# A change to a kernel

A Trainium2 kernel in raw Bass. Each change is traced through the code before it is run; then its result is given, and at the end why.

## The inputs

From the reference program:

~~~python
kernel_name = 'mk_decoder_postln_d1_seqx_r8_d5aff5'
~~~

The reference program's inputs, by name, type and shape:

~~~text
x: float32 [64, 64, 256]
ctx_2048: float32 [64, 64, 256]
mask_1xSxS2_ff0: float32 [1, 64, 64]
L0_attn_qkv: float32 [256, 768]
L0_attn_o_proj: float32 [256, 256]
L0_attn_gamma: float32 [256]
L0_attn_beta: float32 [256]
L0_xattn_Wq: float32 [256, 2048]
L0_xattn_bq: float32 [2048]
L0_xattn_Wk: float32 [256, 512]
L0_xattn_bk: float32 [512]
L0_xattn_Wv: float32 [256, 512]
L0_xattn_bv: float32 [512]
L0_xattn_Wo: float32 [2048, 256]
L0_xattn_qn_w: float32 [128]
L0_xattn_kn_w: float32 [128]
L0_ffn_gate_w: float32 [64, 256]
L0_ffn_gu_w: float32 [64, 128, 256]
L0_ffn_dp_w: float32 [64, 256, 64]
L0_ffn_sh_gate_w: float32 [64, 256]
L0_ffn_sh_up_w: float32 [64, 256]
L0_ffn_sh_down_w: float32 [256, 64]
L0_ffn_sh_gate1_w: float32 [1, 256]
~~~

## The kernel

This version passes the check below. Parts that the changes do not touch are left out, as marked.

~~~python
from collections import namedtuple
from contextlib import ExitStack
import concourse.bass as bass
from concourse import mybir
F32 = mybir.dt.float32
F32R = mybir.dt.float32r
BF16 = mybir.dt.bfloat16
I32 = mybir.dt.int32
U32 = mybir.dt.uint32
ALU = mybir.AluOpType
ACT = mybir.ActivationFunctionType
AX = mybir.AxisListType
P = 128
B, S, D = 64, 64, 256
C = D // P
N = B * S
TILES = N // P
HEADS, KV, HD = 16, 4, 128
PAIRS = HEADS // 2
QW, KW = HEADS * HD, KV * HD
EXPERTS, INNER, TOP_K = 64, 64, 8
# ... lines 22 to 24 left out
XW = 272
# ... lines 26 to 47 left out
HI, LO = 0, 1
PASSES = ((HI, HI), (LO, HI), (HI, LO))
def decoder(nc, x, ctx, mask, qkv, o_proj, gamma, beta, wq, bq, wk, bk, wv, bv, wo, qn_w, kn_w, router, gate_up,
# ... lines 51 to 61 left out
    count = kept.enter_context(nc.sbuf_tensor("count", [P, EXPERTS], F32))
    jump = kept.enter_context(nc.sbuf_tensor("jump", [P, EXPERTS], F32))
    w8 = kept.enter_context(nc.sbuf_tensor("w8", [P, TILES, TOP_K], F32))
    weights = {name: kept.enter_context(nc.semaphore(name)) for name in ("gu_in", "dp_in", "tables_in")}
    scattered = [kept.enter_context(nc.semaphore(f"scattered{n}")) for n in range(2)]
    xrow = [kept.enter_context(nc.sbuf_tensor(f"xrow{n}", [P, XW], F32)) for n in range(2)]
# ... lines 68 to 74 left out
    attention_phase(nc, attention, x, ctx, mask, qkv, o_proj, gamma, beta, wq, bq, wk, bk, wv, bv, wo, qn_w, kn_w,
                    router, x1_d, slot_d, row_d, meta_d, place_d, first_d, bound_d, count, jump, gate_up, down, gu, dp,
                    places, rows, slot_of, weights, scattered, xrow)
# ... lines 78 to 81 left out
    expert_phase(nc, expert, combine, out, slot_d, row_d, meta_d, y_d, shared_d, place_d, first_d, bound_d, count, jump, w8, gu, dp,
                 places, rows, slot_of, weights, scattered, down)
    kept.close()
Tile = namedtuple("Tile", "n slot uses")
def wait_alone(eng, signal, count, held):
    eng.wait_ge(signal, count)
# ... lines 88 to 97 left out
ctx_loaded ctx_hi ctx_lo k_projected v2_projected k_biased v2_copied v2_biased k_squared k_sumsq k_var k_rstd
k_normed k_transposed kt_copied q_projected q_biased q_squared q_sumsq q_var q_rstd q_normed_a q_normed_b q_transposed
qt_copied scored cross_masked cross_max cross_shifted cross_exp cross_sum cross_recip cross_probs cross_pt
cross_pt_copied cross_out ot_hi ot_lo cross_proj h2_done h2_stats h2_moments h2_var h2_rstd x2_normed x2_transposed
x2t_copied routed logits_copied top8 top_removed top_mask top_bias route_exp shared_exp route_kept route_sum
# ... lines 103 to 106 left out
token_named ranked placed counted slots_kept slots_sorted meta_stored row_stored0 row_stored1
""".split()
def attention_phase(nc, sig, x, ctx, mask, qkv, o_proj, gamma, beta, wq, bq, wk, bk, wv, bv, wo, qn_w, kn_w, router,
                    x1_d, slot_d, row_d, meta_d, place_d, first_d, bound_d, count, jump, gate_up, down, gu, dp,
                    places, rows, slot_of, weights, scattered, xrow):
    with ExitStack() as stack:
        def sb(name, shape, dt=F32):
            return stack.enter_context(nc.sbuf_tensor(name, shape, dt))
        wq_w = [sb(f"wq_w{n}", [P, C, QW], F32R) for n in (HI, LO)]
        wkv_w = [sb(f"wkv_w{n}", [P, C, 2 * KW], F32R) for n in (HI, LO)]
# ... lines 117 to 120 left out
        q_work = sb("q_work", [P, 2 * QW])
        bq_b = sb("bq_b", [P, QW])
        bkv_b = sb("bkv_b", [P, 2 * KW])
# ... lines 124 to 132 left out
        x1t = [sb(f"x1t{n}", [P, C, P], F32R) for n in (HI, LO)]
        ctx_in = sb("ctx_in", [P, C, P])
        ctxt = [sb(f"ctxt{n}", [P, C, P], F32R) for n in (HI, LO)]
        k2 = sb("k2", [P, KV, HD])
        v2_new = sb("v2_new", [P, KW])
        k2s = sb("k2s", [P, KV, HD])
        with nc.sbuf_tensor("wo_stage", [P, HEADS * D], F32) as wo_stage:
# ... lines 140 to 142 left out
        router_w = sb("router_w", [P, C, EXPERTS + 1])
# ... lines 144 to 171 left out
        q2 = q_work[:, 0:QW].rearrange("p (h d) -> p h d", d=HD)
        q2s = q_work[:, QW:2 * QW].rearrange("p (h d) -> p h d", d=HD)
# ... lines 174 to 176 left out
        kv_stage = stage_b[:, 0:C * 2 * KW]
        qkv_stage = stage_b[:, C * 2 * KW:C * (2 * KW + 3 * D)]
# ... lines 179 to 190 left out
        x2t = sb("x2t", [P, C, P])
        logits = sb("logits", [P, EXPERTS + 1])
        top = sb("top", [P, TOP_K])
        rest = sb("rest", [P, EXPERTS])
        chosen = sb("chosen", [P, EXPERTS], BF16)
        ranks = sb("ranks", [P, EXPERTS])
        before = sb("before", [P, P], BF16)
        ones = sb("ones", [P, P], BF16)
        starts = sb("starts", [P, EXPERTS])
        ends = sb("ends", [P, EXPERTS])
        beyond = sb("beyond", [P, EXPERTS])
        extra = sb("extra", [P, EXPERTS])
        pages = sb("pages", [P, EXPERTS])
        pages_i = [sb(f"pages_i{n}", [P, EXPERTS], I32) for n in range(2)]
        scan = [sb(f"page_scan{n}", [P, 2 * EXPERTS]) for n in range(2)]
        top_neg = sb("top_neg", [P, 1])
        rexp = sb("rexp", [P, EXPERTS])
        rkept = sb("rkept", [P, EXPERTS])
        rsum = sb("rsum", [P, 1])
        rrec = sb("rrec", [P, 1])
        meta = sb("meta", [P, 2 * EXPERTS])
        which = sb("which", [P, 3])
        bounds = sb("bounds", [P, 3, 3])
        whole_small = sb("whole_small", [P, 2, 3, 2], I32)
        sh_e = sb("sh_e", [P, 1])
        sh_p = sb("sh_p", [P, 1])
        def bank(name, n):
# ... lines 218 to 223 stand in the diff
            if tile is not None:
                stage(tile.n, *which)
        def at_slot(tile, stage, *which):
            if tile is not None:
                stage(tile, *which)
        def flat(a):
            return a.rearrange("p a b -> p (a b)")
        half = HEADS // 2
        SMALL = 9
        LAG = 5
        FIRST = LAG + 1
        TABLES = 8
        def pipeline(eng, step, until=TILES, ahead=None, middle=None):
            def peeled(i):
                step(*(Tile(i - k, (i - k) % 2, (i - k) // 2) if 0 <= i - k < TILES else None
                       for k in range(LAG + 1)))
            for i in range(FIRST):
                if ahead:
# ... lines 242 to 253 left out
            for i in range(until, TILES + LAG):
# ... lines 255 to 257 left out
        def _(sp):
# ... lines 259 to 274 left out
            def store_row(tile):
                t, slot, uses = tile
# ... lines 277 to 280 left out
                sp.dma_start(row_d[bass.ts(t, P), :], xrow[slot][:, :])\
                    .then_inc(sig[f"row_stored{slot}"], 16)
# ... lines 283 to 286 left out
            def load_down():
                sp.wait_ge(sig["qk_projected"], TILES)
                sp.wait_ge(sig["v_projected"], TILES)
                sp.wait_ge(sig["q_projected"], 4 * TILES)
                sp.wait_ge(sig["k_projected"], TILES)
                sp.wait_ge(sig["v2_projected"], TILES)
# ... lines 293 to 304 left out
            def load_most_gate_up():
                sp.wait_ge(sig["q_transposed"], 2 * TILES)
                sp.wait_ge(sig["k_transposed"], TILES)
                sp.wait_ge(sig["v2_biased"], TILES)
                load_gate_up(0, 8)
            def load_last_gate_up():
                sp.wait_ge(sig["cross_proj"], TILES)
                load_gate_up(8, GROUPS)
            def more(t):
                return t is not None and not (isinstance(t, int) and t + 1 >= TILES)
# ... lines 315 to 317 left out
            def clear(t):
                if isinstance(t, int) and t < FAR_FROM:
# ... lines 320 to 322 left out
                elif pages_left:
# ... lines 324 to 329 left out
            def step(a, b, c, d, e, f):
# ... lines 331 to 338 left out
                if c is not None and isinstance(c.n, int) and c.n == TILES - 1:
                    load_down()
                if d is not None and isinstance(d.n, int) and d.n == TILES - 1:
                    load_most_gate_up()
                if e is not None and isinstance(e.n, int) and e.n == TILES - 1:
# ... lines 344 to 351 left out
            sp.dma_start(kv_parts[:, :, 0:KW], split3(wk)).then_inc(sig["wkv_loaded"], 16)
            sp.dma_start(kv_parts[:, :, KW:2 * KW], split3(wv)).then_inc(sig["wkv_loaded"], 16)
            sp.dma_start(ctx_in[:, :, :], ctx[:, :, 0:P]).then_inc(sig["ctx_loaded"], 16)
            def ahead(i):
                if i == 1:
                    sp.dma_start(q_work[:, :].rearrange("p (c n) -> p c n", c=C), split3(wq))\
# ... lines 358 to 361 left out
            pipeline(sp, step, TILES - 2, ahead, middle=all_pages_sent)
# ... lines 363 to 374 left out
            sp.wait_ge(sig["meta_stored"], 16 * TILES)
            for slot in range(2):
                sp.wait_ge(sig[f"row_stored{slot}"], 16 * (TILES // 2))
        @block.gpsimd
        def _(pool):
            nc.gpsimd.memset(minus_half[:, :], -0.5).then_inc(sig["constants"], 1)
            for slot in range(2):
                nc.gpsimd.memset(xrow[slot][:, :], 0.0).then_inc(sig["rows_cleared"], 1)
            nc.gpsimd.memset(zeros[:, :], 0.0).then_inc(sig["rows_cleared"], 1)
            nc.gpsimd.memset(ones[:, :], 1.0).then_inc(sig["tables_made"], 1)
            nc.gpsimd.memset(p1t[:, :], 1.0).then_inc(sig["order_made"], 1)
            nc.gpsimd.iota(count[:, :], [[REGION, EXPERTS]], base=1, channel_multiplier=0,
# ... lines 387 to 394 left out
            for slot in range(2):
                nc.gpsimd.iota(xrow[slot][:, TOK:TOK + 1], [[0, 1]], base=COLS * P * (slot - 2), channel_multiplier=COLS,
# ... lines 397 to 403 left out
            nc.gpsimd.tensor_copy(before[:, :], p1t[:, :]).then_inc(sig["tables_made"], 1)
# ... lines 405 to 418 left out
            def ahead(i):
                if i == 1:
                    pool.wait_ge(sig["wkv_hi"], 1)
                    nc.gpsimd.tensor_tensor(flat(wkv_w[LO][:, :, :]), kv_stage,
                                            flat(wkv_w[HI][:, :, :]).bitcast(F32), ALU.subtract)\
# ... lines 424 to 433 left out
            def scale_x(t):
# ... lines 435 to 437 left out
                nc.gpsimd.tensor_tensor(x_n[:, :], x_g[:, :], beta_b[:, :], ALU.add).then_inc(sig["x_normed"], 1)
# ... lines 439 to 443 left out
            def square_keys(t):
                pool.wait_ge(sig["k_biased"], t + 1)
                nc.gpsimd.tensor_tensor(k2s[:, :, :], k2[:, :, :], k2[:, :, :], ALU.mult).then_inc(sig["k_squared"], 1)
# ... lines 447 to 451 left out
            def scale_keys(t):
                pool.wait_ge(sig["k_rstd"], t + 1)
                nc.gpsimd.tensor_tensor(k2s[:, :, :], k2[:, :, :], k2_rs[:, :].unsqueeze(2).to_broadcast([P, KV, HD]),
                                        ALU.mult).then_inc(sig["k_normed"], 1)
            def bias_values(t):
                if isinstance(t, int) and t == 0:
                    pool.wait_ge(sig["small_loaded"], 16 * SMALL)
                pool.wait_ge(sig["v2_copied"], t + 1)
                pool.wait_ge(sig["cross_out"], 2 * t)
                nc.gpsimd.tensor_tensor(flat(v2[:, :, :]), v2_new[:, :], bkv_b[:, KW:2 * KW], ALU.add)\
                    .then_inc(sig["v2_biased"], 1)
            def scatter(tile, k):
                t, slot, uses = tile
                if k == 0:
                    if isinstance(t, int) and t == 0:
# ... lines 467 to 469 left out
                nc.gpsimd.indirect_dma_start(
                    out=slot_d[:, :],
                    out_offset=bass.IndirectOffsetOnAxis(ap=xrow[slot][:, SLOT8 + k:SLOT8 + k + 1].bitcast(U32), axis=0),
                    in_=xrow[slot][:, :], in_offset=None, bounds_check=SLOT_ROWS - 1, oob_is_err=False)\
                    .then_inc(scattered[slot], 16)
# ... lines 475 to 494 left out
        def _(pe):
            def transpose_in(target, source):
                for c in range(C):
                    last = nc.tensor.transpose(target[:, c * P:(c + 1) * P], source[:, c * P:(c + 1) * P],
                                               identity[:, :])
                return last
            def product(target, left, right):
                for n, (a, b) in enumerate(PASSES):
                    for c in range(C):
                        last = nc.tensor.matmul(target, left[a][:, c, :], right(b, c), start=(n == 0 and c == 0),
                                                stop=(n == len(PASSES) - 1 and c == C - 1))
                return last
# ... lines 507 to 510 left out
            def self_project(t):
                if isinstance(t, int) and t == 0:
                    pe.wait_ge(sig["qkv_lo"], 1)
                pe.wait_ge(sig["xn_lo"], t + 1)
                product(bank_a[:, 1, :], xnt, lambda b, c: qkv_w[b][:, c, 0:2 * D]).then_inc(sig["qk_projected"], 1)
                product(bank_a[:, 0, 0:D], xnt, lambda b, c: qkv_w[b][:, c, 2 * D:3 * D])\
                    .then_inc(sig["v_projected"], 1)
            def self_transpose(t):
                pe.wait_ge(sig["qk_copied"], t + 1)
                pe.wait_ge(sig["v_copied"], t + 1)
                for c in range(2 * C):
                    last = nc.tensor.transpose(bank_a[:, 0, c * P:(c + 1) * P], qk[:, c * P:(c + 1) * P],
                                               identity[:, :])
                last.then_inc(sig["qk_transposed"], 1)
            def self_score(t):
                pe.wait_ge(sig["qkt_copied"], t + 1)
                for c in range(C):
                    last = nc.tensor.matmul(bank_a[:, 1, 0:P], qkt[:, c, :], qkt[:, C + c, :], start=(c == 0),
                                            stop=(c == C - 1))
                last.then_inc(sig["self_scored"], 1)
            def self_probs_transpose(t):
                pe.wait_ge(sig["self_probs"], t + 1)
                pe.wait_ge(sig["x1_lo"], t)
                nc.tensor.transpose(bank_b[:, 0, 0:P], p1n[:, :], identity[:, :]).then_inc(sig["self_pt"], 1)
            def self_attend(t):
                pe.wait_ge(sig["self_pt_copied"], t + 1)
                for c in range(C):
                    last = nc.tensor.matmul(bank_b[:, 0, c * P:(c + 1) * P], v[:, c * P:(c + 1) * P], p1t[:, :],
                                            start=True, stop=True)
                last.then_inc(sig["self_out"], 1)
            def self_output(t):
                if isinstance(t, int) and t == 0:
                    pe.wait_ge(sig["small_loaded"], 16 * SMALL)
                pe.wait_ge(sig["self_ot"], t + 1)
                for c in range(C):
                    last = nc.tensor.matmul(bank_b[:, 0, 0:D], o1t[:, c, :], o_w[:, c, :], start=(c == 0),
                                            stop=(c == C - 1))
                last.then_inc(sig["self_proj"], 1)
            def x1_transpose(t):
                pe.wait_ge(sig["x1_normed"], t + 1)
                transpose_in(bank_b[:, 0, :], x1).then_inc(sig["x1_transposed"], 1)
            def query_project(t, g):
                if isinstance(t, int) and t == 0 and g == 0:
                    pe.wait_ge(sig["wq_lo"], 1)
                if g == 0:
# ... lines 556 to 589 stand in the diff
            def cross_score(t):
                pe.wait_ge(sig["kt_copied"], t + 1)
                pe.wait_ge(sig["qt_copied"], 2 * t + 2)
                for n in range(2):
                    for p in range(PAIRS):
                        last = nc.tensor.matmul(bank_c[:, n, p * S:(p + 1) * S],
                                                q2t[:, n, 2 * p:2 * p + 2, :].rearrange("p h s -> p (h s)"),
                                                k2t[:, p // 2, n * S:(n + 1) * S], start=True, stop=True)
                    last.then_inc(sig["scored"], 1)
            def cross_probs_transpose(t):
                pe.wait_ge(sig["cross_probs"], t + 1)
                pe.wait_ge(sig["h2_done"], t)
                for p in range(PAIRS):
                    last = nc.tensor.transpose(bank_d[:, p // 4, (p % 4) * P:(p % 4 + 1) * P],
                                               s2[:, p, :, :].rearrange("p a b -> p (a b)"), identity[:, :])
                last.then_inc(sig["cross_pt"], 1)
            def cross_attend(t, m):
                if m:
                    pe.wait_ge(sig["ot_lo"], 4 * t + 2)
                else:
                    pe.wait_ge(sig["cross_pt_copied"], t + 1)
                    pe.wait_ge(sig["v2_biased"], t + 1)
                for g in range(2 * m, 2 * m + 2):
                    for n in range(2):
                        last = nc.tensor.matmul(bank_d[:, n, (g % 2) * 256:(g % 2 + 1) * 256],
                                                v2[n * S:(n + 1) * S, g, :], p2t[n * S:(n + 1) * S, 2 * g:2 * g + 2, :],
                                                start=True, stop=True)
                last.then_inc(sig["cross_out"], 1)
            def cross_output(t):
                if isinstance(t, int) and t == 0:
                    pe.wait_ge(sig["wo_lo"], 1)
                pe.wait_ge(sig["ot_lo"], 4 * t + 4)
                for n, (a, b) in enumerate(PASSES):
                    for h in range(HEADS):
                        last = nc.tensor.matmul(bank_d[:, 0, 0:D], o2t[a][:, h, :], wo_w[b][:, h, :],
                                                start=(n == 0 and h == 0),
                                                stop=(n == len(PASSES) - 1 and h == HEADS - 1))
                last.then_inc(sig["cross_proj"], 1)
            def x2_transpose(tile):
# ... lines 629 to 648 stand in the diff
                at(d, query_transpose, 0)
                at_slot(f, x2_transpose)
                at(b, self_project)
                at(f, route_score)
                at(c, self_output)
                at(b, self_transpose)
                at(d, key_transpose)
                at(d, query_transpose, 1)
                at(b, self_score)
                at(f, rank)
                at(e, cross_attend, 1)
                at(d, cross_score)
                at(c, x1_transpose)
                at(a, x_transpose)
                at(e, cross_output)
                at(c, query_project, 0)
                at(c, query_project, 1)
                at(c, query_project, 2)
                at(c, query_project, 3)
# ... lines 668 to 670 left out
                at(c, value_project)
# ... lines 672 to 675 left out
        def _(act):
            def copy(done, target, source, start, count):
                act.wait_ge(sig[start], count)
                nc.scalar.activation(target, source, ACT.Copy).then_inc(sig[done], 1)
            def self_exp(t):
# ... lines 681 to 683 left out
                if isinstance(t, int) and t == 0:
                    copy("wq_hi", flat(wq_w[HI][:, :, :]), q_work[:, :], "wq_loaded", 16)
            def square_queries(t, g):
                act.wait_ge(sig["q_biased"], 4 * t + g + 1)
                nc.scalar.activation(q2s[:, 4 * g:4 * g + 4, :], q2[:, 4 * g:4 * g + 4, :], ACT.Square)\
                    .then_inc(sig["q_squared"], 1)
            def x_high(t):
                copy("xn_hi", flat(xnt[HI][:, :, :]), bank_a[:, 0, 0:D], "xn_transposed", t + 1)
                if isinstance(t, int) and t == 0:
                    copy("wkv_hi", flat(wkv_w[HI][:, :, :]), kv_stage, "wkv_loaded", 32)
            def copy_qk(t):
                copy("qk_copied", qk[:, :], bank_a[:, 1, :], "qk_projected", t + 1)
            def copy_v(t):
                copy("v_copied", v[:, :], bank_a[:, 0, 0:D], "v_projected", t + 1)
            def copy_qkt(t):
                copy("qkt_copied", flat(qkt[:, :, :]), bank_a[:, 0, :], "qk_transposed", t + 1)
            def copy_self_probs(t):
                copy("self_pt_copied", p1t[:, :], bank_b[:, 0, 0:P], "self_pt", t + 1)
            def copy_self_out(t):
                copy("self_ot", flat(o1t[:, :, :]), bank_b[:, 0, 0:D], "self_out", t + 1)
            def x1_high(t):
                copy("x1_hi", flat(x1t[HI][:, :, :]), bank_b[:, 0, 0:D], "x1_transposed", t + 1)
            def ctx_high(t):
                act.wait_ge(sig["v2_projected"], t)
# ... lines 708 to 721 stand in the diff
                act.wait_ge(sig["k_transposed"], t + 1)
                nc.scalar.activation(flat(k2t[:, :, :]), bank_e[:, 0, :], ACT.Copy, scale=key_scale[:, :])\
                    .then_inc(sig["kt_copied"], 1)
            def copy_queries(t, n):
                copy("qt_copied", q2t[:, :, n * half:(n + 1) * half, :].rearrange("p b h s -> p h b s"),
                     flat(bank_c[:, :, :]).rearrange("p (h b s) -> p h b s", b=2, s=S), "q_transposed", 2 * t + n + 1)
            def cross_exp(t):
                act.wait_ge(sig["cross_shifted"], t + 1)
                rows = s2[:, :, :, :].rearrange("p a b c -> p (a b c)")
                nc.scalar.activation(rows, rows, ACT.Exp).then_inc(sig["cross_exp"], 1)
            def cross_out_high(t, m):
                if isinstance(t, int) and t == 0 and m == 0:
                    act.wait_ge(sig["wo_lo"], 1)
                for n in range(2):
                    copy("ot_hi", o2t[HI][:, m * half:(m + 1) * half, n * S:(n + 1) * S],
                         bank_d[:, n, :].rearrange("p (h s) -> p h s", s=S), "cross_out", 2 * t + m + 1)
            def route_exp(t):
                act.wait_ge(sig["top_bias"], t + 1)
                nc.scalar.activation(rexp[:, :], logits[:, 0:EXPERTS], ACT.Exp, bias=top_neg[:, :])\
                    .then_inc(sig["route_exp"], 1)
                nc.scalar.activation(sh_e[:, :], logits[:, EXPERTS:EXPERTS + 1], ACT.Exp, scale=-1.0)\
# ... lines 743 to 767 left out
            copy("qkv_hi", flat(qkv_w[HI][:, :, :]), qkv_stage, "qkv_loaded", 16)
            for part, source in ((bq_b[:, :], bq), (bkv_b[:, 0:KW], bk), (bkv_b[:, KW:2 * KW], bv)):
# ... lines 770 to 775 left out
            act.dma_start(router_w[:, :, :], split3(router)).then_inc(sig["small_loaded"], 16)
            pipeline(act, step)
        @block.vector
        def _(dve):
            def low(done, target, source, high, ready, count):
                dve.wait_ge(sig[ready], count)
# ... lines 782 to 795 left out
            def x_norm(t):
                normalise("x_hat", x_hat[:, :], x_in, x_mv, x_rs, "x", t + 1)
                if isinstance(t, int) and t == 0:
                    low("qkv_lo", flat(qkv_w[LO][:, :, :]), qkv_stage, flat(qkv_w[HI][:, :, :]), "qkv_hi", 1)
            def x_low(t):
                low("xn_lo", flat(xnt[LO][:, :, :]), bank_a[:, 0, 0:D], flat(xnt[HI][:, :, :]), "xn_hi", t + 1)
            def self_mask(t):
                dve.wait_ge(sig["self_scored"], t + 1)
                nc.vector.tensor_tensor(s1[:, :], bank_a[:, 1, 0:P], causal[:, :], ALU.add)\
# ... lines 805 to 809 left out
            def self_normalise(t):
                dve.wait_ge(sig["self_exp"], t + 1)
                nc.vector.reciprocal(p1_rec[:, :], p1_sum[:, :]).then_inc(sig["self_recip"], 1)
                dve.wait_ge(sig["self_recip"], t + 1)
                nc.vector.tensor_scalar_mul(p1n[:, :], p1[:, :], p1_rec[:, :]).then_inc(sig["self_probs"], 1)
                if isinstance(t, int) and t == 0:
                    low("wq_lo", flat(wq_w[LO][:, :, :]), q_work[:, :], flat(wq_w[HI][:, :, :]), "wq_hi", 1)
            def x1_add(t):
                dve.wait_ge(sig["self_proj"], t + 1)
                dve.wait_ge(sig["x_res_loaded"], 16 * t + 16)
                nc.vector.scalar_tensor_tensor(h1[:, :], x_res[:, :], 2.0, bank_b[:, 0, 0:D], ALU.mult, ALU.add)\
                    .then_inc(sig["h1_done"], 1)
                dve.wait_ge(sig["h1_done"], t + 1)
                moments(h1, h1_stat, h1_mv, h1_ve, "h1", t + 1)
            def x1_norm(t):
                dve.wait_ge(sig["x1_stored"], 16 * t)
                normalise("x1_normed", x1[:, :], h1, h1_mv, h1_rs, "h1", t + 1)
            def x1_low(t):
                low("x1_lo", flat(x1t[LO][:, :, :]), bank_b[:, 0, 0:D], flat(x1t[HI][:, :, :]), "x1_hi", t + 1)
            def ctx_low(t):
# ... lines 830 to 836 stand in the diff
                dve.wait_ge(sig[name + "_sumsq"], n1)
                nc.vector.tensor_scalar(ve, ss, 1.0 / HD, RMS_EPS, ALU.mult, ALU.add)\
                    .then_inc(sig[name + "_var"], 1)
            def key_square(t):
                dve.wait_ge(sig["k_squared"], t + 1)
                mean_square(k2s[:, :, :], k2_ss[:, :], k2_ve[:, :], "k", t + 1)
                if isinstance(t, int) and t == 0:
# ... lines 844 to 850 stand in the diff
                dve.wait_ge(sig["q_squared"], 4 * t + 2 * n + 2)
                mean_square(q2s[:, heads, :], q2_ss[:, heads], q2_ve[:, heads], "q", 2 * t + n + 1)
            def query_norm(t):
                dve.wait_ge(sig["q_rstd"], 2 * t + 1)
                nc.vector.tensor_tensor(q2s[:, 0:half, :], q2[:, 0:half, :],
                                        q2_rs[:, 0:half].unsqueeze(2).to_broadcast([P, half, HD]), ALU.mult)\
                    .then_inc(sig["q_normed_a"], 1)
            def cross_mask(t, n):
                dve.wait_ge(sig["scored"], 2 * t + n + 1)
                nc.vector.tensor_tensor(s2[:, :, n, :], bank_c[:, n, :].rearrange("p (a e) -> p a e", e=S),
                                        mask_t[:, :].unsqueeze(1).to_broadcast([P, PAIRS, S]), ALU.add)\
                    .then_inc(sig["cross_masked"], 1)
            rows = s2[:, :, :, :].rearrange("p a b c -> p (a b) c")
            def cross_max(t):
                dve.wait_ge(sig["cross_masked"], 2 * t + 2)
                nc.vector.reduce_max(s2_max[:, :], rows, AX.X).then_inc(sig["cross_max"], 1)
            def cross_shift(t):
                dve.wait_ge(sig["cross_max"], t + 1)
                nc.vector.tensor_tensor(rows, rows, s2_max[:, :].unsqueeze(2).to_broadcast([P, HEADS, S]),
                                        ALU.subtract).then_inc(sig["cross_shifted"], 1)
            def cross_sum(t):
                dve.wait_ge(sig["cross_exp"], t + 1)
                nc.vector.tensor_reduce(s2_sum[:, :], rows, AX.X, ALU.add).then_inc(sig["cross_sum"], 1)
# ... lines 874 to 881 left out
                    low("ot_lo", o2t[LO][:, m * half:(m + 1) * half, n * S:(n + 1) * S],
                        bank_d[:, n, :].rearrange("p (h s) -> p h s", s=S),
                        o2t[HI][:, m * half:(m + 1) * half, n * S:(n + 1) * S], "ot_hi", 4 * t + 2 * m + n + 1)
            def x2_add(t):
                dve.wait_ge(sig["cross_proj"], t + 1)
                dve.wait_ge(sig["x1_res_loaded"], 16 * t + 16)
                nc.vector.tensor_tensor(h2[:, :], x1_res[:, :], bank_d[:, 0, 0:D], ALU.add).then_inc(sig["h2_done"], 1)
                dve.wait_ge(sig["h2_done"], t + 1)
                moments(h2, h2_stat, h2_mv, h2_ve, "h2", t + 1)
            def x2_norm(tile):
                t, slot, uses = tile
                if isinstance(t, int) and t < 2:
                    dve.wait_ge(sig["rows_numbered"], 2)
                else:
                    dve.wait_ge(scattered[slot], 16 * TOP_K * uses)
                    dve.wait_ge(sig[f"row_stored{slot}"], 16 * uses)
                normalise("x2_normed", xrow[slot][:, 0:D], h2, h2_mv, h2_rs, "h2", t + 1)
                token = xrow[slot][:, TOK:TOK + 1]
                nc.vector.tensor_scalar_add(token, token, float(2 * COLS * P)).then_inc(sig["token_named"], 1)
# ... lines 901 to 907 stand in the diff
                nc.vector.tensor_scalar_mul(top_neg[:, :], top[:, 0:1], -1.0).then_inc(sig["top_bias"], 1)
                nc.vector.match_replace(rest[:, :], top[:, :], logits[:, 0:EXPERTS], REMOVED)\
                    .then_inc(sig["top_removed"], 1)
                dve.wait_ge(sig["top_removed"], n1)
                nc.vector.tensor_tensor(chosen[:, :], rest[:, :], logits[:, 0:EXPERTS], ALU.not_equal)\
                    .then_inc(sig["top_mask"], 1)
            def route_weigh(tile):
                t, slot, uses = tile
                n1 = t + 1
                dve.wait_ge(sig["top_mask"], n1)
                dve.wait_ge(sig["route_exp"], n1)
                nc.vector.tensor_tensor(rkept[:, :], rexp[:, :], chosen[:, :], ALU.mult).then_inc(sig["route_kept"], 1)
                dve.wait_ge(sig["shared_exp"], n1)
                nc.vector.tensor_scalar_add(sh_p[:, :], sh_e[:, :], 1.0).then_inc(sig["shared_plus"], 1)
                dve.wait_ge(sig["route_kept"], n1)
                nc.vector.tensor_reduce(rsum[:, :], rkept[:, :], AX.X, ALU.add).then_inc(sig["route_sum"], 1)
                dve.wait_ge(sig["shared_plus"], n1)
                nc.vector.reciprocal(xrow[slot][:, GATE:GATE + 1], sh_p[:, :]).then_inc(sig["shared_gate"], 1)
# ... lines 926 to 931 left out
            def mid_way():
                half_way.append(True)
                dve.wait_ge(sig["counted"], MIDDLE)
                nc.vector.tensor_tensor(pages[:, :], count[:, :], starts[:, :], ALU.subtract)\
                    .then_inc(sig["mid_step"], 1)
                dve.wait_ge(sig["mid_step"], 1)
                nc.vector.tensor_scalar(pages_i[0][:, :], pages[:, :], float(P - 1 - NEAR), 0.0, ALU.add, ALU.max)\
# ... lines 939 to 945 left out
                for k in range(6):
                    dve.wait_ge(sig["mid_step"], 5 + k)
                    old, new, d = scan[k % 2], scan[1 - k % 2], 1 << k
                    nc.vector.tensor_tensor(new[:, EXPERTS:], old[:, EXPERTS:], old[:, EXPERTS - d:2 * EXPERTS - d],
                                            ALU.add).then_inc(sig["mid_step"], 1)
                dve.wait_ge(sig["mid_step"], 11)
                nc.vector.tensor_tensor(pages[:, :], scan[0][:, EXPERTS:], pages[:, :], ALU.subtract)\
                    .then_inc(sig["mid_step"], 1)
                dve.wait_ge(sig["mid_step"], 12)
                nc.vector.tensor_scalar(extra[:, :], pages[:, :], float(P), float(FAR_ROW), ALU.mult, ALU.add)\
                    .then_inc(sig["mid_step"], 1)
                dve.wait_ge(sig["mid_step"], 13)
                nc.vector.tensor_tensor(jump[:, :], extra[:, :], ends[:, :], ALU.subtract).then_inc(sig["mid_step"], 1)
                dve.wait_ge(sig["mid_step"], 14)
            def place(tile):
                t, slot, uses = tile
                n1 = t + 1
                if isinstance(t, int) and t == 0:
                    dve.wait_ge(sig["tables_made"], TABLES)
# ... lines 965 to 973 stand in the diff
                    n2 = t + (1 - MIDDLE)
                    nc.vector.tensor_tensor(beyond[:, :], ranks[:, :], ends[:, :], ALU.is_ge)                        .then_inc(sig["beyond_found"], 1)
                    dve.wait_ge(sig["beyond_found"], n2)
                    nc.vector.tensor_tensor(extra[:, :], beyond[:, :], jump[:, :], ALU.mult)                        .then_inc(sig["beyond_moved"], 1)
                    dve.wait_ge(sig["beyond_moved"], n2)
                    nc.vector.tensor_tensor(ranks[:, :], ranks[:, :], extra[:, :], ALU.add).then_inc(sig["moved"], 1)
                    dve.wait_ge(sig["moved"], n2)
                nc.vector.tensor_tensor(meta[:, 0:EXPERTS], ranks[:, :], chosen[:, :], ALU.mult)\
                    .then_inc(sig["slots_kept"], 1)
                wait_alone(dve, sig["slots_kept"], n1, sig["dve_held"])
                nc.vector.max(xrow[slot][:, SLOT8:SLOT8 + TOP_K].bitcast(U32), meta[:, 0:EXPERTS])\
                    .then_inc(sig["slots_sorted"], 1)
            scratch = stage_b[:, 0:16 * EXPERTS].rearrange("p (n e) -> p n e", e=EXPERTS)
            counts, tiles, opened = (scratch[:, n, :] for n in range(3))
            junk = scratch[:, 3:11, :]
            small = stage_b[:, 16 * EXPERTS:16 * EXPERTS + 96].rearrange("p (n c) -> p n c", c=3)
            expert, pair, group, by_pair, by_group, earlier, n_to, n_before, depth, jump_to, jump_before, jumped, moved, held, \
                far, over, back, skipped, row, start, short, first, base_row, scaled = (small[:, n, :] for n in range(24))
            rowi, place_of = (whole_small[:, n, :, :] for n in range(2))
            cum = scan[0][:, EXPERTS:]
            def table_counts():
                dve.wait_ge(sig["counted"], TILES)
                nc.vector.tensor_tensor(counts, count[:, :], starts[:, :], ALU.subtract)\
# ... lines 997 to 1007 left out
            def table_scan(k):
# ... lines 1009 to 1011 left out
                nc.vector.tensor_tensor(new[:, EXPERTS:], old[:, EXPERTS:], old[:, EXPERTS - d:2 * EXPERTS - d],
                                        ALU.add).then_inc(sig["counted_up"], 1)
# ... lines 1014 to 1016 left out
            def table_find(c):
# ... lines 1018 to 1021 left out
                nc.vector.tensor_scalar(junk[:, 0, :], cum, i, None, ALU.is_le, ALU.add, accum_out=expert[:, c:c + 1])\
                    .then_inc(sig["found"], 1)
                nc.vector.tensor_scalar(junk[:, 1, 0:EXPERTS // 2], scan[0][:, EXPERTS + 1::2], i, None, ALU.is_le,
                                        ALU.add, accum_out=pair[:, c:c + 1]).then_inc(sig["found"], 1)
                nc.vector.tensor_scalar(junk[:, 7, 0:EXPERTS // 6], scan[0][:, EXPERTS + 5::6], i, None, ALU.is_le,
                                        ALU.add, accum_out=group[:, c:c + 1]).then_inc(sig["found"], 1)
# ... lines 1028 to 1031 left out
            def table_depth():
# ... lines 1033 to 1037 left out
                nc.vector.tensor_scalar(start, expert, float(REGION), 1.0, ALU.mult, ALU.add)\
# ... lines 1039 to 1048 left out
                nc.vector.tensor_tensor(by_group, by_group, by_pair, ALU.add)\
                    .then_inc(sig["row_found"], 1)
                dve.wait_ge(sig["row_found"], 3)
                nc.vector.scalar_tensor_tensor(rowi[:, :, 1], expert, float(INNER * GROUP), by_group,
                                               ALU.mult, ALU.add).then_inc(sig["depth"], 1)
            def table_rows():
# ... lines 1055 to 1057 left out
                nc.vector.scalar_tensor_tensor(over, depth, -float(P), held, ALU.mult, ALU.add)\
                    .then_inc(sig["depth"], 1)
                nc.vector.scalar_tensor_tensor(place_of[:, :, 0], pair, 512.0 - 2 * INNER, scaled,
                                               ALU.mult, ALU.add).then_inc(sig["depth"], 1)
                dve.wait_ge(sig["depth"], 10)
                nc.vector.tensor_scalar(short, over, -float(P), 0.0, ALU.add, ALU.min)\
# ... lines 1064 to 1066 left out
            def table_starts():
# ... lines 1068 to 1070 left out
                nc.vector.scalar_tensor_tensor(bounds[:, 1, :], skipped, -float(P), held, ALU.mult, ALU.add)\
                    .then_inc(sig["depth"], 1)
                nc.vector.tensor_tensor(base_row, start, moved, ALU.add).then_inc(sig["depth"], 1)
                dve.wait_ge(sig["depth"], 16)
                nc.vector.scalar_tensor_tensor(row, depth, float(P), back, ALU.mult, ALU.add)\
# ... lines 1076 to 1081 left out
                nc.vector.tensor_tensor(rowi[:, :, 0], first, base_row, ALU.add).then_inc(sig["depth"], 1)
                nc.vector.tensor_tensor(bounds[:, 0, :], first, base_row, ALU.add).then_inc(sig["depth"], 1)
# ... lines 1084 to 1115 left out
            def ahead(i):
                if i == 0:
                    dve.wait_ge(sig["causal_made"], 1)
                elif i == 2:
# ... lines 1120 to 1149 left out
def expert_phase(nc, sig, end, out, slot_d, row_d, meta_d, y_d, shared_d, place_d, first_d, bound_d, count, jump, w8, gu, dp,
                 places, rows, slot_of, weights, scattered, down):
    with ExitStack() as stack:
        def sb(name, shape, dt=F32):
            return stack.enter_context(nc.sbuf_tensor(name, shape, dt))
# ... lines 1155 to 1182 left out
        slots = sb("slots", [P, TILES, TOP_K], U32)
        slots_f = slots[:, :, :].bitcast(F32)
        metas = sb("metas", [P, TILES // 2, 2 * EXPERTS])
        shared_kept = sb("shared_kept", [P, 2 * KEPT, D])
        w_match = sb("w_match", [P, TOP_K, EXPERTS])
        def bank(name, n):
            return stack.enter_context(nc.psum_tensor(name, [P, n, 512], F32))
# ... lines 1190 to 1198 left out
        META_STEPS, META_TILES = (4, 16, 60, 88), TILES // 4
# ... lines 1200 to 1221 left out
        def _(sp):
# ... lines 1223 to 1255 left out
            def load(s):
# ... lines 1257 to 1259 left out
                if number(s) == 0:
                    sp.wait_ge(weights["tables_in"], 48)
                    for slot in range(2):
                        sp.wait_ge(scattered[slot], 16 * TOP_K * (TILES // 2))
# ... lines 1264 to 1295 left out
            for t in range(TILES):
                load_results(t)
        @block.gpsimd
        def _(pool):
# ... lines 1300 to 1329 left out
            for t in range(TILES):
                root(t)
        @block.tensor
        def _(pe):
# ... lines 1334 to 1409 left out
            for t in range(TILES):
                gather(t)
        @block.scalar
        def _(act):
# ... lines 1414 to 1449 left out
            act.wait_ge(sig["w_summed"], TILES)
            for t in range(TILES + 3):
                if t < TILES:
# ... lines 1453 to 1455 left out
            for n in range(4):
                act.wait_ge(end[f"out_stored{n}"], 16 * (TILES // 4))
        @block.vector
        def _(dve):
            def table_slots():
                dve.wait_ge(sig["numbered"], 2)
                dve.wait_ge(weights["tables_in"], 48)
                nc.vector.tensor_scalar(slot_of[:, 0, :], slot_of[:, 0, :], part[:, :], None, ALU.add)\
# ... lines 1464 to 1486 left out
            def name_row(s):
                n = number(s)
                dve.wait_ge(sig["row_matched"], 2 * n + 2)
                nc.vector.tensor_tensor(named[n % 2][:, :], matched[n % 2][:, :], x_in[s % 8][:, :, TOK], ALU.add)\
# ... lines 1491 to 1508 left out
            def copy_y(s):
# ... lines 1510 to 1517 left out
                for j in range(2):
                    last = nc.vector.scalar_tensor_tensor(home[:, j, :], bank_y[:, j, 0:D],
                                                          x_in[s % 8][:, j, GATE:GATE + 1], x_in[s % 8][:, j, 0:D],
                                                          ALU.mult, ALU.add)
                last.then_inc(sig["y_copied"], 1)
            def find_weights(n):
# ... lines 1524 to 1536 left out
                elif stage == 1:
# ... lines 1538 to 1541 left out
                else:
                    dve.wait_ge(sig["w_kept"], t + 1)
                    nc.vector.tensor_reduce(w8[:, t, :], w_match[:, :, :], AX.X, ALU.add).then_inc(sig["w_summed"], 1)
            for s in range(STEPS + 3):
# ... lines 1546 to 1559 left out
                if now and 0 <= n < 3 * TILES:
                    find_weights(n)
            def chain(t, k):
# ... lines 1563 to 1568 left out
                nc.vector.scalar_tensor_tensor(total[t % 4][:, :], results[t % LOADS][:, k, :], w8[:, t, k:k + 1],
                                               total[t % 4][:, :] if k else bank_s[:, t % 4, 0:D], ALU.mult, ALU.add)\
# ... lines 1571 to 1586 left out
            dve.wait_ge(sig["w_summed"], TILES)
            for t in range(TILES + 2):
                for k in range(BY_DVE):
                    if t < TILES:
                        chain(t, k)
                    if 0 <= t - 1 < TILES:
                        if k == 0:
                            stats(t - 1)
                        elif k == 1:
                            moments(t - 1)
                        elif k == 2:
                            spread(t - 1)
                    if k == 2 and 0 <= t - 2 < TILES:
# ... lines 1600 to 1635 left out
~~~

## The check

Each version is built for the chip and then run in the instruction-level simulator with its race detector on. The run must end, and the outputs must be finite and agree with the reference within bounds. A version can fail by a data race, a semaphore race, a deadlock, NaN or inf, wrong values, a read of memory that it has not written, or a refusal by the build. The simulator fills memory that was never written with NaN and refuses most reads of bytes that still belong to an earlier tile.

## Change 1, to the kernel above

~~~diff
--- before.py
+++ after.py
@@ -218,6 +218,8 @@
             return stack.enter_context(nc.psum_tensor(name, [P, n, 512], F32))
         bank_a, bank_b, bank_c, bank_d, bank_e = bank("bank_a", 2), bank("bank_b", 1), bank("bank_c", 2), \
             bank("bank_d", 2), bank("bank_e", 1)
+        bank_r = bank_b[:, 0, D:2 * D]
+        turns = [bank_c[:, 0, :], bank_c[:, 1, :], bank_e[:, 0, :]]
         def split3(w):
             return w.rearrange("(c p) n -> p c n", p=P)
         def at(tile, stage, *which):
@@ -556,34 +558,35 @@
                     pe.wait_ge(sig["x1_lo"], t + 1)
                 if g < 2:
                     pe.wait_ge(sig["cross_masked"], 2 * t)
+                elif g == 2:
+                    pe.wait_ge(sig["kt_copied"], t)
                 else:
-                    pe.wait_ge(sig["q_biased"], 4 * t + g - 1)
-                product(bank_c[:, g % 2, :], x1t, lambda b, c: wq_w[b][:, c, g * 512:(g + 1) * 512])\
+                    pe.wait_ge(sig["q_biased"], 4 * t + 1)
+                product(turns[g % 3], x1t, lambda b, c: wq_w[b][:, c, g * 512:(g + 1) * 512])\
                     .then_inc(sig["q_projected"], 1)
             def key_project(t):
                 if isinstance(t, int) and t == 0:
                     pe.wait_ge(sig["wkv_lo"], 1)
                 pe.wait_ge(sig["ctx_lo"], t + 1)
+                pe.wait_ge(sig["q_biased"], 4 * t + 2)
+                product(turns[1], ctxt, lambda b, c: wkv_w[b][:, c, 0:KW]).then_inc(sig["k_projected"], 1)
+            def value_project(t):
                 pe.wait_ge(sig["q_biased"], 4 * t + 3)
-                product(bank_c[:, 0, :], ctxt, lambda b, c: wkv_w[b][:, c, 0:KW]).then_inc(sig["k_projected"], 1)
-            def value_project(t):
-                pe.wait_ge(sig["q_biased"], 4 * t + 4)
-                product(bank_c[:, 1, :], ctxt, lambda b, c: wkv_w[b][:, c, KW:2 * KW]).then_inc(sig["v2_projected"], 1)
+                product(turns[2], ctxt, lambda b, c: wkv_w[b][:, c, KW:2 * KW]).then_inc(sig["v2_projected"], 1)
             def query_transpose(t, n):
                 pe.wait_ge(sig["q_normed_b" if n else "q_normed_a"], t + 1)
                 if n:
                     pe.wait_ge(sig["qt_copied"], 2 * t + 1)
                 else:
+                    pe.wait_ge(sig["q_biased"], 4 * t + 4)
                     pe.wait_ge(sig["k_biased"], t + 1)
-                    pe.wait_ge(sig["v2_copied"], t + 1)
                 for h in range(half):
                     last = nc.tensor.transpose(bank_c[:, h // 4, (h % 4) * P:(h % 4 + 1) * P], q2s[:, n * half + h, :],
                                                identity[:, :])
                 last.then_inc(sig["q_transposed"], 1)
             def key_transpose(t):
                 pe.wait_ge(sig["k_normed"], t + 1)
-                if not (isinstance(t, int) and t < 2):
-                    pe.wait_ge(sig["logits_copied"], t - 1)
+                pe.wait_ge(sig["v2_copied"], t + 1)
                 for g in range(KV):
                     last = nc.tensor.transpose(bank_e[:, 0, g * P:(g + 1) * P], k2s[:, g, :], identity[:, :])
                 last.then_inc(sig["k_transposed"], 1)
@@ -629,20 +632,19 @@
                 t, slot, uses = tile
                 pe.wait_ge(sig["x2_normed"], t + 1)
                 pe.wait_ge(sig["counted"], t)
-                transpose_in(bank_e[:, 0, :], xrow[slot]).then_inc(sig["x2_transposed"], 1)
+                transpose_in(bank_r, xrow[slot]).then_inc(sig["x2_transposed"], 1)
             def route_score(t):
                 pe.wait_ge(sig["x2t_copied"], t + 1)
                 for c in range(C):
-                    last = nc.tensor.matmul(bank_e[:, 0, 0:EXPERTS + 1], x2t[:, c, :], router_w[:, c, :],
+                    last = nc.tensor.matmul(bank_r[:, 0:EXPERTS + 1], x2t[:, c, :], router_w[:, c, :],
                                             start=(c == 0), stop=(c == C - 1))
                 last.then_inc(sig["routed"], 1)
             def rank(t):
                 if isinstance(t, int) and t == 0:
                     pe.wait_ge(sig["tables_made"], TABLES)
                 pe.wait_ge(sig["top_mask"], t + 1)
-                pe.wait_ge(sig["kt_copied"], min(t + 3, TILES) if isinstance(t, int) else t + 3)
-                nc.tensor.matmul(bank_e[:, 0, 0:EXPERTS], before[:, :], chosen[:, :], start=True, stop=True)
-                nc.tensor.matmul(bank_e[:, 0, EXPERTS:2 * EXPERTS], ones[:, :], chosen[:, :], start=True, stop=True)\
+                nc.tensor.matmul(bank_r[:, 0:EXPERTS], before[:, :], chosen[:, :], start=True, stop=True)
+                nc.tensor.matmul(bank_r[:, EXPERTS:2 * EXPERTS], ones[:, :], chosen[:, :], start=True, stop=True)\
                     .then_inc(sig["ranked"], 1)
             def step(a, b, c, d, e, f):
                 at(c, self_attend)
@@ -708,14 +710,14 @@
                 copy("ctx_hi", flat(ctxt[HI][:, :, :]), flat(ctx_in[:, :, :]), "ctx_loaded", 16 * t + 16)
             def copy_values(t):
                 act.wait_ge(sig["v2_biased"], t)
-                copy("v2_copied", v2_new[:, :], bank_c[:, 1, :], "v2_projected", t + 1)
+                copy("v2_copied", v2_new[:, :], turns[2], "v2_projected", t + 1)
                 if isinstance(t, int) and t == 0:
                     copy("wo_hi", flat(wo_w[HI][:, :, :]), wo_stage[:, :], "wo_loaded", 16)
             def copy_cross_probs(t):
                 copy("cross_pt_copied", flat(p2t[:, :, :]), flat(bank_d[:, :, :]), "cross_pt", t + 1)
             def copy_x2(t):
                 act.wait_ge(sig["routed"], t)
-                copy("x2t_copied", flat(x2t[:, :, :]), bank_e[:, 0, 0:D], "x2_transposed", t + 1)
+                copy("x2t_copied", flat(x2t[:, :, :]), bank_r, "x2_transposed", t + 1)
             def copy_keys(t):
                 if isinstance(t, int) and t == 0:
                     act.wait_ge(sig["key_scale"], 1)
@@ -830,7 +832,7 @@
                 low("ctx_lo", flat(ctxt[LO][:, :, :]), flat(ctx_in[:, :, :]), flat(ctxt[HI][:, :, :]), "ctx_hi", t + 1)
             def bias_keys(t):
                 dve.wait_ge(sig["k_projected"], t + 1)
-                nc.vector.tensor_tensor(flat(k2[:, :, :]), bank_c[:, 0, :], bkv_b[:, 0:KW], ALU.add)\
+                nc.vector.tensor_tensor(flat(k2[:, :, :]), turns[1], bkv_b[:, 0:KW], ALU.add)\
                     .then_inc(sig["k_biased"], 1)
             def mean_square(squares, ss, ve, name, n1):
                 nc.vector.tensor_reduce(ss, squares, AX.X, ALU.add).then_inc(sig[name + "_sumsq"], 1)
@@ -844,7 +846,7 @@
                     low("wo_lo", flat(wo_w[LO][:, :, :]), wo_stage[:, :], flat(wo_w[HI][:, :, :]), "wo_hi", 1)
             def query_bias(t, g):
                 dve.wait_ge(sig["q_projected"], 4 * t + g + 1)
-                nc.vector.tensor_tensor(q_work[:, g * 512:(g + 1) * 512], bank_c[:, g % 2, :],
+                nc.vector.tensor_tensor(q_work[:, g * 512:(g + 1) * 512], turns[g % 3],
                                         bq_b[:, g * 512:(g + 1) * 512], ALU.add).then_inc(sig["q_biased"], 1)
             def query_square(t, n):
                 heads = slice(n * half, (n + 1) * half)
@@ -901,7 +903,7 @@
             def route_choose(t):
                 n1 = t + 1
                 dve.wait_ge(sig["routed"], n1)
-                nc.vector.tensor_copy(logits[:, :], bank_e[:, 0, 0:EXPERTS + 1]).then_inc(sig["logits_copied"], 1)
+                nc.vector.tensor_copy(logits[:, :], bank_r[:, 0:EXPERTS + 1]).then_inc(sig["logits_copied"], 1)
                 wait_alone(dve, sig["logits_copied"], n1, sig["dve_held"])
                 nc.vector.max(top[:, :], logits[:, 0:EXPERTS]).then_inc(sig["top8"], 1)
                 dve.wait_ge(sig["top8"], n1)
@@ -965,9 +967,9 @@
                 else:
                     dve.wait_ge(sig["counted"], t)
                 dve.wait_ge(sig["ranked"], n1)
-                nc.vector.tensor_tensor(ranks[:, :], bank_e[:, 0, 0:EXPERTS], count[:, :], ALU.add)\
+                nc.vector.tensor_tensor(ranks[:, :], bank_r[:, 0:EXPERTS], count[:, :], ALU.add)\
                     .then_inc(sig["placed"], 1)
-                nc.vector.tensor_tensor(count[:, :], bank_e[:, 0, EXPERTS:2 * EXPERTS], count[:, :], ALU.add)\
+                nc.vector.tensor_tensor(count[:, :], bank_r[:, EXPERTS:2 * EXPERTS], count[:, :], ALU.add)\
                     .then_inc(sig["counted"], 1)
                 dve.wait_ge(sig["placed"], n1)
                 if half_way:
~~~

### Trace

**1. The hunks in order.**
- Setup: `bank_r = bank_b[:, 0, D:2 * D]` is columns 256..511 of the single bank of `bank_b`. `turns` lists bank_c 0, bank_c 1 and bank_e.
- `query_project`: targets become `turns[g % 3]`; g=2 waits `kt_copied >= t`, g=3 waits `q_biased >= 4t+1`.
- `key_project` goes to bank_c 1 and waits `q_biased >= 4t+2`. `value_project` goes to bank_e and waits 4t+3.
- `query_transpose(0)` gains `q_biased >= 4t+4` and loses `v2_copied`.
- `key_transpose` loses `logits_copied` and gains `v2_copied >= t+1`.
- `x2_transpose`, `route_score`, `rank` write `bank_r`; `rank` loses its `kt_copied` wait.
- ACT `copy_values` reads `turns[2]`; `copy_x2` reads `bank_r`.
- DVE `bias_keys` and `query_bias` follow `turns`; `route_choose` and `place` read `bank_r`.

**2. Shapes and space.** No PSUM tensor is added. The banks are 2+1+2+2+1 = 8, all of PSUM. `bank_r` is [128, 256] fp32: `transpose_in` writes 0:128 and 128:256, `route_score` 0:65, `rank` 0:64 and 64:128. Everything stays in bytes 1024..2047 of one bank. `copy_x2` reads all 256 columns, both halves written by the two transposes. PE writes PSUM, while ACT and DVE read it, so each operand is legal.

**3. Bank_c 0 for tile t.** The sequence is g=0, g=3, then `query_transpose`. g=0 waits `cross_masked >= 2t`. For t=0 that is 0; for t=5 it is 10, so both score halves of tiles 0..4 have been read. `cross_score(d)` of tile t-1 stands earlier in the same PE step. g=3 waits `q_biased >= 4t+1`, the DVE read of g=0. `query_transpose(t, 0)` waits 4t+4, the read of g=3. For t=31 these are 125 and 128. Each reader is covered.

**4. Bank_c 1.** g=1 is read at `q_biased` 4t+2, which `key_project` awaits. Its result is read by `bias_keys`, and `query_transpose` keeps `k_biased >= t+1`. The second query transpose keeps `qt_copied >= 2t+1`. This bank closes.

**5. Bank_e.** g=2 follows `key_transpose(t-1)`; `kt_copied >= t` says ACT has read tiles 0..t-1 (0 for t=0). `value_project` waits 4t+3, the read of g=2. `key_transpose(t)` waits `v2_copied >= t+1`, the ACT read. Routing no longer touches this bank, so the dropped `logits_copied` and `kt_copied` waits have no remaining job there.

**6. Could the new waits lock up?** `query_project(3)` needs only the bias of g=0, and the PE has issued g=0 before. `key_project` needs g=1, `value_project` needs g=2. Each awaited increment hangs on an earlier PE instruction. The DVE and ACT step orders are left out. The three projection waits ask for fewer `q_biased` increments than before, while `query_transpose(0)` asks for all four, in the following step. No cycle appears in the printed lines.

**7. Order of bytes inside `bank_r`.** `x2_transpose(t)` waits `counted >= t`, the last `place` read of the previous tile. `placed` precedes `counted` on the same in-order DVE queue. `route_score` waits `x2t_copied`. `rank` waits `top_mask`, which follows `logits_copied`. The routing bytes alone are ordered.

**8. Does sharing the bank spoil accumulation?** The Trainium skill's PSUM page says a first matmul clears the written-bits of the whole bank in its quadrants. `route_score` issues c=0 and c=1 back to back, and `self_output` does likewise. No other group on the PE queue stands between the two parts of either. Matmuls complete in program order, so no partial sum is replaced. Data outside the written columns survives a clear. Values stay right on this count.

**9. Are engines kept apart in the shared bank?** The same page says PE writing while ACT or DVE reads the same bank and quadrant is a collision even at disjoint columns. All operands here span 128 partitions, so all four quadrants are shared. The rows of `bank_b` on the PE step are:
- `self_attend(c)`: writes 0:256.
- `x2_transpose(f)`: writes 256:512.
- `route_score(f)`: writes 256:321.
- `self_output(c)`: writes 0:256.
- `rank(f)`: writes 256:384.
- `x1_transpose(c)`: writes 0:256.

**10. `route_score` then `self_output`.** Take step i=5: f is tile 0, c is tile 3. `route_score(0)` raises `routed` to 1. DVE then runs `nc.vector.tensor_copy(logits[:, :], bank_r[:, 0:EXPERTS + 1])`. On the PE the next `bank_b` instruction is `self_output(3)`, whose wait is `pe.wait_ge(sig["self_ot"], t + 1)`, value 4. That is raised by ACT's `copy_self_out(3)`, not by DVE. Nothing in `self_output` awaits `logits_copied`. Could ACT order imply it? ACT's copy depends on `self_out`, issued at the top of the step; it reads no logits, and its printed code carries no such wait. If that copy is already done, the PE writes columns 0:256 just while DVE reads 256:321 of the same bank. At t=16 and t=31 for f the same lines stand.

**11. A second pair, `self_attend` then `x2_transpose`.** `self_out` releases ACT to read 0:256. `x2_transpose(0)` waits `x2_normed >= 1` and `counted >= 0`; neither names `self_ot >= 4`. The query transpose between them waits on tile 2's DVE and ACT work, not on this ACT read. A PE write to 256:512 may therefore meet ACT's read. Before the change the routing transpose went to bank_e, so this pair did not exist.

**12. A third pair.** After `self_output(3)`, DVE's `x1_add` reads 0:256, while `rank(0)` waits only `top_mask`. Also `place` reads `bank_r` after `ranked`, and `x1_transpose(3)` waits `x1_normed >= 4`. The DVE order that might separate these is left out. Steps 10 and 11 do not depend on it.

**13. Weighing.** The rotation of bank_c and bank_e closes at every reuse, and the column values in `bank_b` would be right. What remains open is cross-engine access to one PSUM bank, met first at step 5, with pairs repeated per tile. Bytes are disjoint, so the failure rests on the check counting bank conflicts as races, which it is expected to do. The forecast is a data race on `bank_b`; a pass remains possible if only bytes are compared.

Verdict before the run: it fails with a data race (chance of passing: 36 in 100).

### Result

The version failed with a data race.

~~~text
PsumBankConflict: PSUM bank conflict (core 0): PE WRITE(bank_b) and the earlier Activation READ(bank_b) both use PSUM bank 2, partitions 0-31, and nothing orders them: the earlier instruction is Activation instruction #81 and engine PE is only synchronized with Activation instructions through #79.
Prior Instruction I-3194 : ACT Activation wait:S[self_out]>=4 out=[dt.float32@o1t_set:[[256, 128], [1, 256]]] in=[dt.float32@bank_b_set:[[512, 128], [1, 256]], 0, 1, 0] func=ActivationFunctionType.Copy  update:S[self_ot]++1
Current Instruction I-1794 :  PE Matmult wait:S[x2t_copied]>=1 out=[dt.float32@bank_b_set+256:[[512, 128], [1, 65]]] in=[dt.float32@router_w_set:[[130, 128], [1, 65]], dt.float32@x2t_set:[[256, 128], [1, 128]]] start_tensor_calc=True stop_tensor_calc=False tile_size=(128, 128) tile_position=(0, 0) 
~~~

## Trying a fix

Step 11 found the unordered read: Activation #81 (`self_out` >= 4, I-3194) is `copy_self_out(3)`. The PE write I-1794 is `route_score(0)`, not the named transpose; `x2t_copied` >= 1 leaves PE knowing Activation only through #79. Routing needs a bank without that stream.

~~~diff
--- before.py
+++ after.py
@@ -219,5 +219,5 @@
         bank_a, bank_b, bank_c, bank_d, bank_e = bank("bank_a", 2), bank("bank_b", 1), bank("bank_c", 2), \
             bank("bank_d", 2), bank("bank_e", 1)
-        bank_r = bank_b[:, 0, D:2 * D]
+        bank_r = bank_e[:, 0, 0:D]
         turns = [bank_c[:, 0, :], bank_c[:, 1, :], bank_e[:, 0, :]]
         def split3(w):
@@ -561,4 +561,6 @@
                 elif g == 2:
                     pe.wait_ge(sig["kt_copied"], t)
+                    if not (isinstance(t, int) and t < 3):
+                        pe.wait_ge(sig["counted"], t - 2)
                 else:
                     pe.wait_ge(sig["q_biased"], 4 * t + 1)
@@ -587,4 +589,6 @@
             def key_transpose(t):
                 pe.wait_ge(sig["k_normed"], t + 1)
+                if not (isinstance(t, int) and t < 2):
+                    pe.wait_ge(sig["logits_copied"], t - 1)
                 pe.wait_ge(sig["v2_copied"], t + 1)
                 for g in range(KV):
@@ -632,4 +636,5 @@
                 t, slot, uses = tile
                 pe.wait_ge(sig["x2_normed"], t + 1)
+                pe.wait_ge(sig["v2_copied"], min(t + 3, TILES) if isinstance(t, int) else t + 3)
                 pe.wait_ge(sig["counted"], t)
                 transpose_in(bank_r, xrow[slot]).then_inc(sig["x2_transposed"], 1)
@@ -644,4 +649,5 @@
                     pe.wait_ge(sig["tables_made"], TABLES)
                 pe.wait_ge(sig["top_mask"], t + 1)
+                pe.wait_ge(sig["kt_copied"], min(t + 3, TILES) if isinstance(t, int) else t + 3)
                 nc.tensor.matmul(bank_r[:, 0:EXPERTS], before[:, :], chosen[:, :], start=True, stop=True)
                 nc.tensor.matmul(bank_r[:, EXPERTS:2 * EXPERTS], ones[:, :], chosen[:, :], start=True, stop=True)\
~~~

Routing leaves `bank_b`, and the three-bank rotation stays. In `bank_e`, `v2_copied`, `logits_copied`, `kt_copied` and `counted` order value projection, routing, key transpose, ranking and the next g=2. Three of these waits stood at nearly the same PE positions in the passing kernel. The new `counted` wait deadlocks if DVE places tile f only after `query_bias(c, 2)`; its step order is left out, but the earlier `rank` makes the safe order likely. Chance of passing: 77 in 100.

The patched version passed the check.

The run confirms that the `bank_b` conflict is gone and that this build neither deadlocks nor races; the patched version was not run on a chip. The patch cures the fault, but puts routing back into `bank_e`: g=2 of tile t now awaits `place` of tile t-3. The try's "Routing needs a bank without that stream" is too strict: waits that order every such pair in `bank_b` would meet the rule too, though none were tried. That DVE reaches it in time was a guess at left-out lines, borne out here. With routing in the step, `key_transpose`'s `v2_copied` wait is redundant. No hunk was tested alone.

## Why change 1 failed

The line at fault is `bank_r = bank_b[:, 0, D:2 * D]`, which puts routing in the bank of self-attention. The deciding rule comes from the message and the Trainium skill's PSUM page: two engines must be ordered per bank and 32-partition quadrant, even at disjoint columns. Before the change the same ACT read was safe because `route_score` wrote `bank_e`.

On a chip. A chip would be harmed when the accesses overlap: by that page the hardware raises `PSUM_COLLISION`, and the colliding read mostly returns wrong data.

The trace in hindsight. The forecast was right. Steps 9 and 11 decided it: the bank rule, and ACT's read of tile 3 left open against routing. The reported writer is `route_score(0)`, a pair the trace never listed.

Step 11's "may therefore meet ACT's read" picks `x2_transpose(0)`. The reported write waits `x2t_copied >= 1`, so `copy_x2(0)` is #79 or earlier; it waited for `x2_transposed` before #81 on the same queue. That pair was ordered, and the sentence is false.

Step 12's "waits only `top_mask`" is false: tile 0 also waits `tables_made >= 8`.

Step 9's list of `bank_b` writes is incomplete: `self_probs_transpose` also writes columns 0:128 of that bank. Step 10's "t=31" is false: with f at tile 31, c would be tile 34 of 32, so no `self_output` is issued in that step.

Step 10's DVE pair was not reported; steps 6, 10, 11 and 12 leaned on left-out engine orders. The patched version has none of the `bank_b` pairs between routing and self-attention. The result settles step 13's doubt: disjoint bytes in one bank count.

To carry over. When a PSUM region moves into another stage's bank, pair each access of one stage with each access of the other by a different engine in the same quadrant, reads with reads too, and find for each pair the waits and queue order that keep the two apart.
